# A change to a kernel

A Trainium2 kernel in raw Bass. Each change is traced through the code before it is run; then its result is given, and at the end why.

## The inputs

From the reference program:

~~~python
kernel_name = 'mk_early_fusion_d2_tok_img768_r4_cfbe97'
~~~

The reference program's inputs, by name, type and shape:

~~~text
x: float32 [4, 3, 64, 64]
txt: float32 [4, 128, 192]
L0_tok_W0: float32 [64, 48]
L0_tok_b0: float32 [64]
L0_tok_W1: float32 [64, 192]
L0_tok_b1: float32 [64]
L0_tok_W2: float32 [64, 768]
L0_tok_b2: float32 [64]
L0_tok_Wf: float32 [192, 192]
L0_tok_bf: float32 [192]
L0_tok_idx0: int32 [4096]
L0_tok_idx1: int32 [1024]
L0_tok_idx2: int32 [256]
L0_attn_W_attn: float32 [192, 576]
L0_attn_b_attn: float32 [576]
L0_ffn_phi: float32 [192, 32, 32]
L0_ffn_scale: float32 [1]
L0_ffn_w1: float32 [32, 192, 768]
L0_ffn_b1: float32 [32, 768]
L0_ffn_w2: float32 [32, 768, 192]
L0_ffn_b2: float32 [32, 192]
L1_attn_W_qkv: float32 [192, 576]
L1_attn_b_qkv: float32 [576]
L1_ffn_w1: float32 [768, 192]
L1_ffn_b1: float32 [768]
L1_ffn_w2: float32 [192, 768]
L1_ffn_b2: float32 [192]
~~~

## The kernel

This version passes the check below. Parts that the changes do not touch are left out, as marked.

~~~python
from contextlib import ExitStack
import numpy as np
import concourse.bass as bass
from concourse import mybir
ALU = mybir.AluOpType
ACT = mybir.ActivationFunctionType
AX = mybir.AxisListType
F32 = mybir.dt.float32
BF16 = mybir.dt.bfloat16
I32 = mybir.dt.int32
F32R = mybir.dt.float32r
P = 128
NB = 4
NT = 3
T = NT * P
D = 192
DR = D - P
FC = 96
# ... lines 19 to 23 left out
NE, NS, HID = 32, 32, 768
NC = HID // P
KC = NE * NS // P
EPC = P // NS
RING = 4
HALF = HID // 2
EW = HID + HALF + NC * D
LN_EPS, L2_EPS, TQ_EPS = 1e-5, 1e-12, 1e-5
# ... lines 32 to 35 left out
def steps():
    def normal(layer, b):
        return [("stats", layer, b), ("norm", layer, b)]
    def turn(layer, b, *chunk):
        return [(kind, layer, b, *chunk) for kind in ("turn", "turn_h", "turn_l")]
    def attend(b):
        more = b + 1 < NB
        return [
            ("scores", b, 0), *([("mix", b - 1, NG - 1)] if b else []),
            *(turn(0, b + 1) if 0 < b and more else []), *early[b],
# ... lines 46 to 56 stand in the diff
        ("fuse", 0, 1), ("stats", 0, 0), ("fuse", 1, 1), ("norm", 0, 0), ("stats", 0, 1), ("fuse", 2, 1),
        ("turn_h", 0, 0), ("turn_l", 0, 0), ("turn", 0, 0), ("norm", 0, 1), ("fuse", 3, 1), ("qkv", 0),
        ("qkv_out", 0), ("turn", 0, 1), ("v", 0), ("turn_h", 0, 1), ("turn_l", 0, 1), ("stats", 0, 2),
        *attend(0), *attend(1), *attend(2), *attend(3), ("mix", 3, NG - 1), ("weigh", 0), ("stats", 1, 2),
        ("join", 3)]
    moe = []
    last = NB * NT - 1
    for u in range(NB * NT):
        b, t = divmod(u, NT)
        turns = t == 1 and b < NB - 1
# ... lines 67 to 90 left out
    layer1 = [
# ... lines 92 to 94 left out
        ("combine", 2, 1), *normal(2, 2), ("qkv3", 1), ("v3", 1), ("combine", 3, 0), ("combine", 3, 1),
        ("score", 1), ("turn_h", 2, 2), ("turn", 2, 2), ("turn_l", 2, 2), ("combine", 3, 2), ("stats", 2, 3),
        ("read", 0), ("norm", 2, 3), ("qkv3", 2), ("turn", 2, 3), ("turn_l", 2, 3), ("turn_h", 2, 3),
        ("v3", 2), ("read", 1), ("stats", 3, 0), ("score", 2), ("norm", 3, 0), ("qkv3", 3), ("turn", 3, 0),
        ("turn_l", 3, 0), ("turn_h", 3, 0), ("v3", 3), ("hidden", 0), ("stats", 3, 1), ("score", 3),
        ("norm", 3, 1), ("read", 2), ("stats", 3, 2), *turn(3, 1), ("read", 3), ("norm", 3, 2), ("hidden", 1),
        ("turn", 3, 2), ("turn_h", 3, 2), ("stats", 3, 3), ("turn_l", 3, 2), ("norm", 3, 3), ("down", 0),
        ("hidden", 2), ("turn", 3, 3), ("turn_l", 3, 3), ("turn_h", 3, 3), ("down", 1), ("hidden", 3),
        ("down", 2), ("down", 3)]
    return attention + moe, layer1
# ... lines 105 to 114 stand in the diff
        return [("f2",), ("f1",), ("o2",), ("o1",), ("z2", 0), ("z2", 1), ("z1", 0), ("z1", 1)]
    if kind == "fine":
        return [("f0", *n)]
    if kind == "own":
        return [("o0", *n)]
    if kind == "blend":
        return [("y", *n)]
    if kind == "turn":
        return [("xT", *n, c) for c in range(2)] if len(n) == 2 else [("xT", *n)]
    if kind in ("qkv", "qkv3"):
        return [(kind, *n, m) for m in range(3)]
    if kind in ("v", "v3"):
# ... lines 127 to 144 left out
    if kind in ("score", "read", "hidden", "down"):
        return [(kind, *n, m) for m in range({"score": 2, "hidden": NC}.get(kind, NT))]
    return []
def plan_banks(before, after):
    fixed = {"logits": (0, 1), "cwT": (6, 7), "gamma": (6, 7)}
    use, count, turn = {}, [0] * 8, 0
    for s in before + after:
        for j in jobs_of(s):
# ... lines 153 to 158 left out
            else:
                bank, turn = turn % 8, turn + 1
# ... lines 161 to 163 left out
def build(nc, x0, x1, x2, idx, txt, w0, w1t, w2t, wf, tok_b, bf, interp, ident_in, causal_in,
          decay_in, wa, ba_qk, ba_v, phi_in, scale_in, ew, eb1, eb2, wq, bq_qk, bq_v, fw1, fb1, fw2,
          fb2, out):
    before, after = steps()
    use = plan_banks(before, after)
    with ExitStack() as ctx:
        def sb(name, shape, dt=F32):
            return ctx.enter_context(nc.sbuf_tensor(name, shape, dt))
        def sem(name):
            return ctx.enter_context(nc.semaphore(name))
        h = sb("h", [P, NB, NT, D])
        ident = sb("ident", [P, P])
        causal = sb("causal", [P, NT, P])
        decay = sb("decay", [P, T])
        ones = sb("ones", [P, P])
# ... lines 179 to 182 left out
        scale_c = bias_col[:, 17:18]
# ... lines 184 to 200 left out
        phi_h = sb("phi_h", [P, 2, NE * NS], F32R)
        eb1_s = sb("eb1_s", [P, NE, NC])
        eb2_s = sb("eb2_s", [P, KC, D])
        def region(name, *variants):
            views, most = [], 0
            for n, variant in enumerate(variants):
                with ExitStack() as lot:
                    got, size = [], 0
                    for m, (label, shape, dt) in enumerate(variant):
                        t = lot.enter_context(nc.sbuf_tensor(label or f"{name}_gap{n}_{m}", shape, dt))
                        size += int(np.prod(shape[1:])) * (2 if dt == BF16 else 4)
                        if label:
                            got.append(t[tuple(slice(None) for _ in shape)])
                    views.append(got)
                    most = max(most, size)
            sb(f"{name}_region", [P, most // 4])
            return views
        (xn, xT_h, xT_l, xT_s), (hT, fw_s) = region(
            "x",
            [("xn", [P, 2, NT, D], F32), ("xT_h", [P, 2, T], F32R), ("xT_l", [P, 2, T], F32R),
             ("xT_s", [P, 2, T], F32R)],
            [("hT", [P, 2, NC * P], F32), ("fw_s", [P, 2 * HID], F32)])
# ... lines 223 to 232 stand in the diff
        low_s = [w[:, 0:HID] for w in weights]
# ... lines 234 to 250 stand in the diff
             ("oT", [P, NG, T], F32), (None, [P, 4568], F32), ("v_s", [P, 3, NT, VW], F32)],
            [(None, [P, SLOTS + CWT + 4224], F32), ("wa_h", [P, 2, 3 * D], F32R)],
            [("slotsT", [P, 2, NE, NB, NS], F32), ("cwT", [P, NB, KC, T], F32), ("ex", [P, 2, NE, NS], F32),
             ("dw", [P, 2, NE, NS], F32), ("cw", [P, 2, NE, NS], F32)],
            [(None, [P, SLOTS + CWT], F32), ("eok", [P, KC, NB, D], F32)],
            [("y_out", [P, NB, NT, D], F32), ("v3_h", [P, 3, NT, D], F32R), ("v3_l", [P, 3, NT, D], F32R),
# ... lines 257 to 263 stand in the diff
        def raw(ap):
            return ap.bitcast(F32)
        ps = [ctx.enter_context(nc.psum_tensor(f"ps{k}", [P, 512], F32)) for k in range(8)]
        bank_full = [sem(f"bank_full{k}") for k in range(8)]
        bank_drained = [sem(f"bank_drained{k}") for k in range(8)]
        idx_in, tok_in, txt_in, phi_in_s, tern_in, attn_in, layer1_in = (
            sem(n) for n in ("idx_in", "tok_in", "txt_in", "phi_in", "tern_in", "attn_in", "layer1_in"))
# ... lines 271 to 278 stand in the diff
            sem(n) for n in ("q3_h_ready", "v3_ready", "v3_h_ready", "v3_parts", "sc_ready", "sc_h_ready", "sc_parts",
                             "hid_h_ready"))
        hid_parts = [sem(f"hid_parts{k}") for k in range(2)]
        dve_chain, pool_chain = sem("dve_chain"), sem("pool_chain")
        stats_ready, rstd_ready = ([sem(f"{n}{b}") for b in range(NB)] for n in ("stats_ready", "rstd_ready"))
        xn_ready, xT_h_ready = ([sem(f"{n}{r}") for r in range(2)] for n in ("xn_ready", "xT_h_ready"))
        shifted, exps_ready, rsum_ready, total_ready, dw_ready, cw_ready = (
            sem(n) for n in ("shifted", "exps_ready", "rsum_ready", "total_ready", "dw_ready", "cw_ready"))
        expert_b_in = sem("expert_b_in")
        key_pad = sem("key_pad")
        landed = [sem(f"weights_landed{j}") for j in range(RING)]
        hid_full, hid_done, eo_full, eo_drained = (sem(n) for n in ("hid_full", "hid_done", "eo_full", "eo_drained"))
        h_biased = sem("h_biased")
        out_ready, stored = sem("out_ready"), sem("stored")
        def refill(pe, job):
            bank, n = use[job]
            if n > 1:
                pe.wait_ge(bank_drained[bank], n - 1)
            return ps[bank]
        def filled(inst, job):
            inst.then_inc(bank_full[use[job][0]], 1)
        def await_fill(eng, job):
            bank, n = use[job]
            eng.wait_ge(bank_full[bank], n)
            return ps[bank]
        def drained(inst, job):
            inst.then_inc(bank_drained[use[job][0]], 1)
        def await_drain(eng, job):
            bank, n = use[job]
            eng.wait_ge(bank_drained[bank], n)
        def turn_number(layer, b):
            return (NB * layer + b) // 2 + 1
        def await_xn_free(eng, layer, b):
            n = NB * layer + b - 2
            if n >= 0:
                layer, b = divmod(n, NB)
                await_fill(eng, ("slots", b, 2) if layer == 1 else ("xT", layer, b, 1))
# ... lines 316 to 319 left out
        def _(sp):
            sp.dma_start(idx_s[:, :], idx).then_inc(idx_in, 16)
            sp.dma_start(phi_s, chunked(phi_in)).then_inc(phi_in_s, 16)
            sp.dma_start(scale_c[:, :], scale_in.partition_broadcast(P)).then_inc(phi_in_s, 16)
            sp.dma_start(ident[:, :], ident_in).then_inc(tok_in, 16)
            sp.dma_start(w0_s, w0).then_inc(tok_in, 16)
            sp.dma_start(w1_s, chunked(w1t, FC)).then_inc(tok_in, 16)
            sp.dma_start(w2_s, chunked(w2t, FC)).then_inc(tok_in, 16)
            sp.dma_start(wf_s, chunked(wf, 64)).then_inc(tok_in, 16)
            sp.dma_start(i_s, interp).then_inc(tok_in, 16)
            sp.dma_start(tokb_c[0:64, :], tok_b).then_inc(tok_in, 16)
            sp.dma_start(bias_row[:, 1, :], bf.partition_broadcast(P)).then_inc(tok_in, 16)
            sp.dma_start(h[:, :, NT - 1, :], txt.rearrange("b t d -> t b d")).then_inc(txt_in, 16)
            sp.dma_start(wa_s, chunked(wa)).then_inc(attn_in, 16)
            sp.dma_start(bias_col[:, 18:25], ba_qk).then_inc(attn_in, 16)
            sp.dma_start(bias_row[:, 0, :], ba_v.partition_broadcast(P)).then_inc(attn_in, 16)
            sp.dma_start(causal[:, :, :], causal_in).then_inc(attn_in, 16)
            sp.dma_start(wq_s[:, :, :], chunked(wq)).then_inc(layer1_in, 16)
            sp.dma_start(bqqk_c, bq_qk).then_inc(layer1_in, 16)
            sp.dma_start(bias_row[:, 2, :], bq_v.partition_broadcast(P)).then_inc(layer1_in, 16)
            sp.dma_start(bias_row[:, 3, :], fb2.partition_broadcast(P)).then_inc(layer1_in, 16)
            sp.dma_start(fb1_c[:, :], fb1).then_inc(layer1_in, 16)
            sp.dma_start(decay[:, :], decay_in).then_inc(layer1_in, 16)
            sp.dma_start(eb1_s[:, :, :], eb1).then_inc(expert_b_in, 16)
            for j in range(EPC):
# ... lines 345 to 350 stand in the diff
            for j in range(RING // 2, RING):
                load_expert(j, j)
            sp.dma_start(fw1_s, chunked(fw1)).then_inc(tern_in, 16)
            for e in range(RING, 2 * RING):
                sp.wait_ge(eo_full, e + 1 - RING)
                load_expert(e, e - RING)
            sp.wait_ge(tern1_done, 1)
            sp.dma_start(fw2_s, fw2.rearrange("(c p) n -> p c n", p=P)).then_inc(tern_in, 16)
            with sp.Fori(2, NE // RING) as it:
                for j in range(RING):
                    sp.wait_ge(eo_full, it * RING + (j + 1 - RING))
                    load_expert(it * RING + j, j)
            for b in range(NB):
                for first, n in ((0, NT),) if b < NB - 1 else ((0, 2), (2, 1)):
                    sp.wait_ge(out_ready, NT * b + first + n)
                    sp.dma_start(out[b, P * first:P * (first + n)].rearrange("(t p) d -> p t d", p=P),
                                 y_out[:, b, first:first + n, :]).then_inc(stored, 16)
            sp.wait_ge(stored, 16 * (NB + 1))
        @block.gpsimd
        def _(pool):
            chain = [0]
            def link(inst):
                chain[0] += 1
                inst.then_inc(pool_chain, 1)
                pool.wait_ge(pool_chain, chain[0])
            pool.memset(ones[:, :], 1.0).then_inc(cleared, 1)
# ... lines 377 to 382 left out
            for j in range(8):
                pool.indirect_dma_start(g1[:, j, :, :].rearrange("p b f -> p (b f)"), None, x1,
                                        bass.IndirectOffsetOnAxis(ap=idx_s[:, 32 + j:33 + j], axis=0)
                                        ).then_inc(gathered[1], 16)
            for j in range(32):
                pool.indirect_dma_start(g0[:, j // GP, j % GP, :, :].rearrange("p b f -> p (b f)"), None, x0,
                                        bass.IndirectOffsetOnAxis(ap=idx_s[:, j:j + 1], axis=0)
                                        ).then_inc(gathered[0][j // GP][j % GP // EARLY], 16)
            pool.memset(v_s[:, :, :, D:VW], 0.0).then_inc(cleared, 1)
# ... lines 392 to 397 stand in the diff
                if u >= 2:
                    await_fill(pool, ("cwT", u - 2, 1))
                for v in range(2):
                    some = slice(16 * v, 16 * v + 16)
                    pool.tensor_tensor(dw[:, r, some, :], ex[:, r, some, :],
                                       sm[:, r, 3, some].unsqueeze(2).to_broadcast([P, 16, NS]), ALU.mult
                                       ).then_inc(dw_ready, 1)
                pool.wait_ge(total_ready, u + 1)
                link(pool.tensor_scalar(sm[:, r, 5, :], sm[:, r, 1, :], tot[:, r, 2:3], None, ALU.mult))
# ... lines 407 to 409 left out
            def do_v3(b):
# ... lines 411 to 414 left out
            def do_score(b):
# ... lines 416 to 419 left out
            def do_hidden(b):
                pool.wait_ge(xn_ready[b % 2], NT * turn_number(3, b))
                for t in range(NT):
                    pool.tensor_tensor(h[:, b, t, :], h[:, b, t, :], bias_row[:, 3, :], ALU.add).then_inc(h_biased, 1)
                for m in range(0, NC, 2):
                    pool.wait_ge(hid_h_ready, NC * b + m + 1)
                    pool.tensor_tensor(hid_l[:, b % 2, m, :], act1[:, (NC * b + m) % 4, :],
                                       raw(hid_h[:, b % 2, m, :]), ALU.subtract).then_inc(hid_parts[0], 1)
            def do_key_pad():
# ... lines 429 to 435 stand in the diff
                    table[s[0]](*s[1:])
            do_key_pad()
            for s in after:
                if s[0] in table:
                    table[s[0]](*s[1:])
        @block.scalar
        def _(act):
# ... lines 443 to 452 stand in the diff
                p = await_fill(act, ("o2",))
                drained(act.activation(o2, p[0:64, 0:64].rearrange("e (b n) -> e b n", b=NB), ACT.Identity,
                                       bias=tokb_c[0:64, 2:3]), ("o2",))
                p = await_fill(act, ("o1",))
                drained(act.activation(o1, p[0:64, 0:256].rearrange("e (b n) -> e b n", b=NB), ACT.Identity,
                                       bias=tokb_c[0:64, 1:2]), ("o1",))
                for v in range(2):
                    p = await_fill(act, ("z2", v))
                    drained(act.copy(z_s[64:80, 2 * v:2 * v + 2, :], p[0:16, 0:2 * D].rearrange("n (b d) -> n b d", b=2)),
                            ("z2", v))
                for v in range(2):
                    p = await_fill(act, ("z1", v))
                    drained(act.copy(z_s[0:64, 2 * v:2 * v + 2, :], p[0:64, 0:2 * D].rearrange("n (b d) -> n b d", b=2)),
                            ("z1", v))
            def do_own(v):
                p = await_fill(act, ("o0", v))
                drained(act.activation(o0[:, v, :, :], p[0:64, :].rearrange("e (b n) -> e b n", b=NB),
                                       ACT.Identity, bias=tokb_c[0:64, 0:1]), ("o0", v))
            def do_turn(layer, b, *chunk):
                for c in chunk or range(2):
                    p = await_fill(act, ("xT", layer, b, c))
                    if c == 0:
                        act.copy(xT_h[:, b % 2, :], p[:, 0:T]).then_inc(xT_h_ready[b % 2], 1)
                    else:
                        act.copy(xT_s[0:DR, b % 2, :], p[0:DR, 0:T]).then_inc(xT_h_ready[b % 2], 1)
            def do_qkv_out(b):
                act.wait_ge(attn_in, 64)
                r = b % 2
                p = await_fill(act, ("qkv", b, 0))
                drained(act.activation(q_s[:, r, 0, :], p[:, 0:T], ACT.Identity, bias=baqk_c[:, 0:1]), ("qkv", b, 0))
                p = await_fill(act, ("qkv", b, 1))
                queries, keys = slice(0, DR), slice(DR, P)
                for n, to in enumerate((queries, keys)):
                    act.activation(q_s[to, r, 1, :], p[queries, 0:T], ACT.Identity, bias=baqk_c[queries, 1:2])
                    inst = act.activation(k_s[to, r, 2, :], p[keys, 0:T], ACT.Identity,
                                          bias=some_bias_c[keys, n:n + 1], scale=which_c[keys, n:n + 1])
                drained(inst, ("qkv", b, 1))
            def do_scores(b, g):
                for hd in range(HG * g, HG * g + HG):
                    p = await_fill(act, ("far", b, hd))
                    drained(act.activation(att[:, hd % HG + HG * ((NG * b + g) % 2), 1, :], p[:, 0:T], ACT.Relu,
                                           scale=float(HS) ** -0.5), ("far", b, hd))
            def do_mix(b, g):
                p = await_fill(act, ("mix", b, g))
                if g == 0 and b:
                    await_fill(act, ("join", b - 1, NT - 1))
                drained(act.copy(oT[:, g, :], p[:, 0:T]), ("mix", b, g))
# ... lines 500 to 504 left out
            def do_shares_out(u):
                b, t = divmod(u, NT)
                for v in range(2):
                    p = await_fill(act, ("cwT", u, v))
                    drained(act.copy(cwT[:, b, 4 * v:4 * v + 4, P * t:P * t + P],
                                     p[:, :].rearrange("p (k n) -> p k n", k=4)), ("cwT", u, v))
            def do_slots_out(b):
                for v in range(2):
                    job = ("slots", b, v)
                    p = await_fill(act, job)
                    drained(act.copy(slotsT[:, 0, 16 * v:16 * v + 16, b, :],
                                     p[:, :].rearrange("p (e s) -> p e s", s=NS)), job)
                if b < NB - 1:
                    job = ("slots", b, 2)
                    p = await_fill(act, job)
                    for v in range(2):
                        for rows in (slice(0, DR), slice(DR, P)):
                            inst = act.copy(slotsT[rows, 1, 16 * v:16 * v + 16, b, :],
                                            p[DR * v:DR * v + DR, :].rearrange("p (e s) -> p e s", s=NS))
                    drained(inst, job)
            def do_experts():
                act.wait_ge(expert_b_in, 16 * (EPC + 1))
                def gelu(e, j):
                    act.wait_ge(hid_full, e + 1)
                    for m in range(NC):
                        inst = act.activation(hT[:, j % 2, P * m:P * m + P],
                                              ps[2 * (j % 2) + m // 3][:, P * (m % 3):P * (m % 3) + P], ACT.Gelu,
                                              bias=eb1_s[:, bass.ds(e, 1), m:m + 1].rearrange("p e m -> p (e m)"))
                    inst.then_inc(hid_done, 1)
# ... lines 534 to 536 left out
            def do_qkv3(b):
                act.wait_ge(layer1_in, 96)
                for m in range(3):
                    p = await_fill(act, ("qkv3", b, m))
                    for to, rows, at in (((0, slice(0, P), slice(0, P)),),
# ... lines 542 to 544 left out
                        inst = act.activation(q3_h[rows, b % 2, to, :], p[at, 0:T], ACT.Identity,
                                              bias=bqqk_c[at, m:m + 1])
                    inst.then_inc(q3_h_ready, 1)
            def do_v3(b):
                for t in range(NT):
                    act.wait_ge(v3_ready, NT * b + t + 1)
                    act.copy(v3_h[:, b % 3, t, :], v3[:, t, :]).then_inc(v3_h_ready, 1)
            def do_score(b):
                for v in range(2):
                    act.wait_ge(sc_ready, 2 * b + v + 1)
                    act.copy(sc_h[:, b % 2, v, :], sc[:, v, :]).then_inc(sc_h_ready, 1)
            def do_hidden(b):
                for m in range(NC):
                    p = await_fill(act, ("hidden", b, m))
                    n = NC * b + m
                    if n >= 4:
# ... lines 561 to 567 stand in the diff
            for s in before:
                if s[0] in table:
                    table[s[0]](*s[1:])
            do_experts()
            for s in after:
                if s[0] in table:
                    table[s[0]](*s[1:])
        @block.vector
        def _(dve):
            chain = [0]
            def link(inst):
                chain[0] += 1
                inst.then_inc(dve_chain, 1)
                return chain[0]
# ... lines 582 to 615 stand in the diff
                    link(dve.tensor_reduce(gsum[:, 0:2], fw1_s, AX.X, ALU.add, apply_absolute_value=True))
                    settle()
                    inst = dve.scalar_tensor_tensor(out=gsum[:, 0:1], in0=gsum[:, 1:2], scalar=0.5, in1=gsum[:, 0:1],
                                                    op0=ALU.mult, op1=ALU.add)
                else:
                    inst = dve.tensor_reduce(gsum[:, 2:3], fw2_s, AX.XY, ALU.add, apply_absolute_value=True)
                inst.then_inc(abs_sums, 1)
            def ternary(n):
                job, one, (w, to) = ("gamma", n), slice(n, n + 1), ((fw1_s, tern1), (fw2_s, tern2))[n]
                p = await_fill(dve, job)
                drained(dve.tensor_scalar(gamma[:, one], p[:, 0:1], 1.0 / (D * HID), TQ_EPS, ALU.mult, ALU.add), job)
                await_drain(dve, job)
# ... lines 628 to 635 left out
                if n == 0:
                    dve.nop().then_inc(tern1_done, 1)
            def do_split_wa():
# ... lines 639 to 641 left out
                dve.tensor_tensor(wa_l, wa_s, raw(wa_h), ALU.subtract).then_inc(wa_ready, 1)
            def do_split_wq():
# ... lines 644 to 646 left out
                dve.tensor_tensor(wq_l, wq_s[:, :, :], raw(wq_h), ALU.subtract).then_inc(wq_ready, 1)
            def do_coarse():
                dve.wait_ge(gathered[2], 32)
                dve.tensor_copy(r2.rearrange("p b j f -> p j b f"), g2).then_inc(regrouped, 1)
                dve.wait_ge(gathered[1], 128)
                dve.tensor_copy(r1.rearrange("p b j f -> p j b f"), g1).then_inc(regrouped, 1)
                p = await_fill(dve, ("f2",))
                drained(dve.tensor_copy(f2, p[0:FC, :].rearrange("f (b g n) -> f b g n", b=NB, g=8)), ("f2",))
                p = await_fill(dve, ("f1",))
                drained(dve.tensor_copy(f1, p[0:FC, :].rearrange("f (b g n) -> f b g n", b=NB, g=2)), ("f1",))
            def do_fine(v):
# ... lines 658 to 661 left out
                p = await_fill(dve, ("f0", v))
                drained(dve.tensor_copy(f0[:, v, :], p[0:48, :]), ("f0", v))
            def do_fuse(b, v):
                p = await_fill(dve, ("y", b, v))
                drained(dve.tensor_tensor(h[:, b, v, :], p[:, 0:D], bias_row[:, 1, :], ALU.add), ("y", b, v))
            def do_early_stats(b):
                dve.wait_ge(txt_in, 16)
                await_drain(dve, ("y", b, 0))
                for t in (0, 2):
                    link(dve.bn_stats(st6[:, b, t, :], h[:, b, t, :]))
            def do_stats(layer, b):
# ... lines 673 to 676 left out
                else:
                    kind = {1: "join", 2: "combine", 3: "read"}[layer]
# ... lines 679 to 711 left out
            def do_qkv_out(b):
                dve.wait_ge(attn_in, 64)
                p = await_fill(dve, ("qkv", b, 2))
                for n in range(2):
                    inst = dve.tensor_scalar(k_s[:, b % 2, n, :], p[:, 0:T], baqk_c[:, 2:3], which_c[:, n:n + 1],
# ... lines 717 to 759 left out
            def do_weigh(u):
# ... lines 761 to 769 left out
            def do_slots_out(b):
                if b == NB - 1:
                    job = ("slots", b, 2)
                    p = await_fill(dve, job)
                    for v in range(2):
                        for rows in (slice(0, DR), slice(DR, P)):
                            inst = dve.tensor_copy(slotsT[rows, 1, 16 * v:16 * v + 16, b, :],
                                                   p[DR * v:DR * v + DR, :].rearrange("p (e s) -> p e s", s=NS))
                    drained(inst, job)
            def do_experts():
                dve.wait_ge(expert_b_in, 16 * (EPC + 1))
                dve.nop().then_inc(eo_drained, 2)
                def four(it):
                    for j in range(RING):
                        dve.wait_ge(eo_full, it * RING + j + 1)
                        for b in range(NB):
                            inst = dve.tensor_tensor(
# ... lines 787 to 805 left out
            def do_qkv3(b):
                for m in range(3):
                    job = ("qkv3", b, m)
                    p = await_fill(dve, job)
                    dve.wait_ge(q3_h_ready, 3 * b + m + 1)
                    for low, to, high, at in (((q3_l[:, b % 2, 0, :], slice(0, P), 0, slice(0, P)),),
# ... lines 812 to 814 left out
                        inst = dve.scalar_tensor_tensor(out=low[to, :], in0=p[at, 0:T], scalar=bqqk_c[at, m:m + 1],
                                                        in1=raw(q3_h[at, b % 2, high, :]), op0=ALU.add,
                                                        op1=ALU.subtract)
                    drained(inst, job)
            def do_v3(b):
                for t in range(NT):
                    job = ("v3", b, t)
                    p = await_fill(dve, job)
                    if b:
                        dve.wait_ge(v3_parts, NT * (b - 1) + t + 1)
                    drained(dve.tensor_tensor(v3[:, t, :], p[:, 0:D], bias_row[:, 2, :], ALU.add), job)
                    await_drain(dve, job)
                    dve.nop().then_inc(v3_ready, 1)
            def do_score(b):
                for v in range(2):
                    job = ("score", b, v)
                    p = await_fill(dve, job)
                    if b:
                        dve.wait_ge(sc_parts, 2 * b + v - 1)
                    if v:
                        link(dve.tensor_tensor(sc[:, 1, 0:2 * P], p[:, 0:2 * P], decay[:, 0:2 * P], ALU.mult))
                        inst = dve.tensor_tensor(sc[:, 1, 2 * P:T], p[:, 2 * P:T], decay[:, 0:P], ALU.mult)
                        settle()
                    else:
                        inst = dve.tensor_tensor(sc[:, 0, :], p[:, 0:T], decay[:, :], ALU.mult)
                    drained(inst, job)
                    await_drain(dve, job)
                    dve.nop().then_inc(sc_ready, 1)
# ... lines 843 to 845 left out
            def do_hidden(b):
                for m in range(NC):
                    await_drain(dve, ("hidden", b, m))
                    dve.tensor_copy(hid_h[:, b % 2, m, :], act1[:, (NC * b + m) % 4, :]).then_inc(hid_h_ready, 1)
                    if m % 2:
                        dve.wait_ge(hid_h_ready, NC * b + m + 1)
                        dve.tensor_tensor(hid_l[:, b % 2, m, :], act1[:, (NC * b + m) % 4, :],
                                          raw(hid_h[:, b % 2, m, :]), ALU.subtract).then_inc(hid_parts[1], 1)
            def do_down(b):
                for t in range(NT):
                    job = ("down", b, t)
                    p = await_fill(dve, job)
                    dve.wait_ge(h_biased, NT * b + t + 1)
                    drained(dve.scalar_tensor_tensor(out=y_out[:, b, t, :], in0=p[:, 0:D], scalar=gamma[:, 1:2],
# ... lines 860 to 866 stand in the diff
                     "peak": do_peak, "weigh": do_weigh,
                     "slots_out": do_slots_out, "v": do_v, "v3": do_v3, "combine": do_combine, "qkv3": do_qkv3,
                     "score": do_score, "read": do_read, "hidden": do_hidden, "down": do_down}
            for s in before:
                if s[0] in table:
                    table[s[0]](*s[1:])
            do_experts()
            for s in after:
                if s[0] in table:
                    table[s[0]](*s[1:])
        @block.tensor
        def _(pe):
            def accumulate(o, pairs):
                for n, (lhsT, rhs) in enumerate(pairs):
                    mm = pe.matmul(o, lhsT, rhs, start=(n == 0), stop=(n == len(pairs) - 1))
                return mm
            def split(one, other):
                (ah, al), (bh, bl) = one, other
                return [(ah, bh), (ah, bl), (al, bh)]
            def five_passes(wh, wl, xh, xl, xs):
                return split((wh[:, 0], wl[:, 0]), (xh, xl)) + [(wh[:, 1], xs), (wl[:, 1], xs)]
            def tokens(b, cols):
                return (x[:, b % 2, cols] for x in (xT_h, xT_l, xT_s))
            def flip(pairs):
                return [(x, w) for w, x in pairs]
# ... lines 892 to 908 stand in the diff
                filled(pe.matmul(p[:, 0:1], ones[:, :], gsum[:, 2 * n:2 * n + 1], start=True, stop=True), ("gamma", n))
            def do_coarse():
                pe.wait_ge(tok_in, 16 * 8)
                for n, (job, rows) in enumerate(((("f2",), r2), (("f1",), r1))):
                    pe.wait_ge(regrouped, n + 1)
                    p = refill(pe, job)
                    for b in range(NB):
                        mm = pe.transpose(p[0:FC, P * b:P * b + P], rows[:, b, :, :].rearrange("p j f -> p (j f)"),
                                          ident[:, :])
                    filled(mm, job)
                await_drain(pe, ("f2",))
                p = refill(pe, ("o2",))
                filled(accumulate(p[0:64, 0:64], [(w2_s[:, g, :], f2[:, :, g, :]) for g in range(8)]), ("o2",))
                await_drain(pe, ("f1",))
                p = refill(pe, ("o1",))
                filled(accumulate(p[0:64, 0:256], [(w1_s[:, g, :], f1[:, :, g, :]) for g in range(2)]), ("o1",))
                for n, o, level, name in ((16, o2, 2, "2"), (64, o1, 1, "1")):
                    await_drain(pe, ("o" + name,))
                    for v in range(2):
                        p = refill(pe, ("z" + name, v))
                        for i in range(2):
                            mm = pe.matmul(p[0:n, D * i:D * i + D], o[:, 2 * v + i, :], wf_s[:, level, :],
                                           start=True, stop=True)
                        filled(mm, ("z" + name, v))
            def do_fine(v):
                pe.wait_ge(regrouped, 4 + 2 * v)
                p = refill(pe, ("f0", v))
                for b in range(NB):
                    mm = pe.transpose(p[0:48, P * b:P * b + P], r0[:, v, b, :, :].rearrange("p j f -> p (j f)"),
                                      ident[:, :])
                filled(mm, ("f0", v))
            def do_own(v):
                await_drain(pe, ("f0", v))
                p = refill(pe, ("o0", v))
                filled(pe.matmul(p[0:64, :], w0_s, f0[:, v, :], start=True, stop=True), ("o0", v))
            def do_blend(b, v):
                for i in range(2):
                    await_drain(pe, ("z2", i))
                    await_drain(pe, ("z1", i))
                p = refill(pe, ("y", b, v))
                pe.matmul(p[:, 0:D], i_s[:, P * v:P * v + P], z_s[:, b, :], start=True, stop=False)
            def do_fuse(b, v):
                await_drain(pe, ("o0", v))
                p = ps[use[("y", b, v)][0]]
                filled(pe.matmul(p[:, 0:D], o0[:, v, b, :], wf_s[:, 0, :], start=False, stop=True), ("y", b, v))
            def do_turn(layer, b, *chunk):
                pe.wait_ge(xn_ready[b % 2], NT * turn_number(layer, b))
                for c in chunk or range(2):
                    first, n = ((0, P), (P, DR))[c]
                    p = refill(pe, ("xT", layer, b, c))
                    for t in range(NT):
                        mm = pe.transpose(p[0:n, P * t:P * t + P], xn[:, b % 2, t, first:first + n], ident[:, :])
# ... lines 961 to 980 left out
            def do_v3(b):
                project_v("v3", b, wq_h, wq_l)
            def do_scores(b, g):
# ... lines 984 to 989 left out
                for kind, spans in (("near", ((0, 0, P, 0), (1, P, P, P), (2, 2 * P, P, 2 * P))),
                                    ("far", ((0, P, 2 * P, 0), (1, 2 * P, P, 2 * P)))):
                    banks = [refill(pe, (kind, b, hd)) for hd, _ in heads]
                    for n, (kt, src, width, dst) in enumerate(spans):
                        for p, (hd, rows) in zip(banks, heads):
                            mm = pe.matmul(p[:, dst:dst + width], k_s[rows, r, g, P * kt:P * kt + P],
# ... lines 996 to 999 left out
            def do_mix(b, g):
# ... lines 1001 to 1011 left out
                for n, (kt, far, src, width, dst) in enumerate(spans):
                    for i, hd in enumerate(heads):
                        mm = pe.matmul(p[32 * i:32 * i + 32, dst:dst + width],
# ... lines 1015 to 1018 left out
            def do_join(b):
                for g in range(NG):
                    await_drain(pe, ("mix", b, g))
                for t in range(NT):
                    p = refill(pe, ("join", b, t))
                    for g in range(NG):
                        mm = pe.transpose(p[:, P * g:P * g + P], oT[:, g, P * t:P * t + P], ident[:, :])
# ... lines 1026 to 1039 left out
            def do_slots(u):
                b, t = divmod(u, NT)
                pe.wait_ge(dw_ready, 2 * u + 1)
                weights = [dw[:, u % 2, 16 * v:16 * v + 16, :].rearrange("p e s -> p (e s)") for v in range(2)]
                start, stop = t == 0, t == NT - 1
                for v in range(2):
# ... lines 1046 to 1048 left out
                    mm = pe.matmul(p[:, :], xn[:, b % 2, t, 0:P], weights[v], start=start, stop=stop)
# ... lines 1050 to 1052 left out
                for v in range(2):
                    mm = pe.matmul(p[DR * v:DR * v + DR, :], xn[:, b % 2, t, P:D], weights[v],
# ... lines 1055 to 1057 left out
            def do_shares(u):
                pe.wait_ge(cw_ready, u + 1)
                for v in range(2):
                    p = refill(pe, ("cwT", u, v))
                    for k in range(4):
                        e = EPC * (4 * v + k)
                        mm = pe.transpose(p[:, P * k:P * k + P],
                                          cw[:, u % 2, e:e + EPC, :].rearrange("p e s -> p (e s)"), ident[:, :])
                    filled(mm, ("cwT", u, v))
            def do_experts():
# ... lines 1068 to 1071 left out
                def up(e):
# ... lines 1073 to 1079 left out
                    for i in range(3):
                        for v in range(2):
                            rows = slice(DR * v, DR * v + DR)
                            mm = pe.matmul(o[3 * v + i], high_s[j][rows, P * i:P * i + P],
# ... lines 1084 to 1086 left out
                def down(e):
                    pe.wait_ge(hid_done, e + 1)
                    pe.wait_ge(eo_drained, e + 1)
                    for m in range(NC):
                        mm = pe.matmul(ps[4 + e % 2][:, 0:D], hT[:, e % 2, P * m:P * m + P], ew2_s[e % RING][:, m, :],
# ... lines 1092 to 1100 left out
                pe.wait_ge(eo_drained, NE + 2)
# ... lines 1102 to 1108 left out
            def do_score(b):
                r = b % 2
                for m in range(3):
                    await_drain(pe, ("qkv3", b, m))
# ... lines 1113 to 1137 left out
            def do_hidden(b):
                r = b % 2
                for c in range(2):
                    await_drain(pe, ("xT", 3, b, c))
                for m in range(NC):
                    p = refill(pe, ("hidden", b, m))
                    filled(accumulate(p[:, 0:T], [(tern1[:, c, P * m:P * m + P], x[:, r, :])
                                                  for c, x in ((0, xT_h), (0, xT_l), (1, xT_s))]), ("hidden", b, m))
            def do_down(b):
                for k in range(2):
                    pe.wait_ge(hid_parts[k], NC // 2 * (b + 1))
                for t in range(NT):
# ... lines 1150 to 1156 stand in the diff
                     "qkv3": do_qkv3, "score": do_score, "read": do_read, "hidden": do_hidden, "down": do_down}
            for s in before:
                if s[0] in table:
                    table[s[0]](*s[1:])
            do_experts()
            for s in after:
                if s[0] in table:
                    table[s[0]](*s[1:])
def interpolation(n_in, n_out):
    pos = np.clip((np.arange(n_out, dtype=np.float32) + 0.5) * np.float32(n_in / n_out) - 0.5, 0.0, n_in - 1)
# ... lines 1167 to 1181 left out
def kernel(**inputs):
# ... lines 1183 to 1186 left out
    def table(p):
# ... lines 1188 to 1220 left out
        "ident": np.eye(P, dtype=np.float32), "causal": causal_tiles(), "decay": decay_tiles(),
# ... lines 1222 to 1236 left out
~~~

## The check

Each version is built for the chip and then run in the instruction-level simulator with its race detector on. The run must end, and the outputs must be finite and agree with the reference within bounds. A version can fail by a data race, a semaphore race, a deadlock, NaN or inf, wrong values, a read of memory that it has not written, or a refusal by the build. The simulator fills memory that was never written with NaN and refuses most reads of bytes that still belong to an earlier tile.

## Change 1, to the kernel above

~~~diff
--- before.py
+++ after.py
@@ -46,11 +46,11 @@
             ("scores", b, 1), ("mix", b, 0), *([("join", b - 1)] if b else []),
             *([("qkv", b + 1), ("qkv_out", b + 1)] if more else []), *middle[b],
             ("scores", b, 2), ("mix", b, 1), *([("v", b + 1)] if more else []), *late[b]]
-    early = [[("norm", 0, 2), ("stats", 0, 3)], [], [("norm", 1, 0)], turn(1, 0, 0)]
+    early = [[("norm", 0, 2), ("stats", 0, 3), ("phi_scale",)], [("phi_high",), ("phi_low",)], [("norm", 1, 0)], turn(1, 0, 0)]
     middle = [[], [("norm", 0, 3)], [("stats", 1, 1)], turn(1, 0, 1)]
     late = [[], [("stats", 1, 0)], [], [("norm", 1, 1), ("logits", 0), ("peak", 0)]]
     attention = [
-        ("phi_norms",), ("coarse",), ("fine", 0), ("own", 0), ("phi",),
+        ("phi_norms",), ("coarse",), ("fine", 0), ("own", 0),
         *((kind, b, 0) for b in range(NB) for kind in ("blend", "fuse")),
         *(("blend", b, 1) for b in range(NB)), *(("early_stats", b) for b in range(NB)), ("fine", 1), ("own", 1),
         ("split_wa",),
@@ -105,10 +105,8 @@
 def jobs_of(step):
     kind, *n = step
     n = tuple(n)
-    if kind == "phi":
-        return [("phi", 1), ("phi", 2)]
     if kind == "phi_norms":
-        return [("phi", 0)]
+        return [("phi", v) for v in range(2)]
     if kind == "gamma":
         return [step]
     if kind == "coarse":
@@ -223,10 +221,11 @@
         fw1_s = fw_s.rearrange("p (c n) -> p c n", c=2)
         fw2_s = fw_s[:, 0:NC * D].rearrange("p (c n) -> p c n", c=NC)
         expert = [(f"ew_{j}", [P, EW], F32) for j in range(RING)]
-        weights, (phi_l, wa_l, wa_s), (q3_h, q3_l, wq_h, wq_l) = region(
+        weights, (phi_s, sq, phi_l, wa_l, wa_s), (q3_h, q3_l, wq_h, wq_l) = region(
             "weights",
             expert,
-            [(None, [P, RING // 2 * EW], F32), ("phi_l", [P, 2, NE * NS], F32R),
+            [("phi_s", [P, 2, NE * NS], F32), ("sq", [P, 2, NE * NS], F32),
+             (None, [P, RING // 2 * EW - 4 * NE * NS], F32), ("phi_l", [P, 2, NE * NS], F32R),
              ("wa_l", [P, 2, 3 * D], F32R), ("wa_s", [P, 2, 3 * D], F32)],
             [("q3_h", [P, 2, 4, T], F32R), ("q3_l", [P, 2, 3, T], F32R), ("wq_h", [P, 2, 3 * D], F32R),
              ("wq_l", [P, 2, 3 * D], F32R)])
@@ -234,17 +233,17 @@
         high_s = [w[:, HID:HID + HALF] for w in weights]
         ew2_s = [w[:, HID + HALF:EW].rearrange("p (m d) -> p m d", d=D) for w in weights]
         SLOTS, CWT = 2 * NE * NB * NS, NB * KC * T
-        (prep, (sq, w0_s, w1_s, w2_s, wf_s, i_s), attn, (wa_h,), moe, (eok,),
+        (prep, (w0_s, w1_s, w2_s, wf_s, i_s), attn, (wa_h,), moe, (eok,),
          (y_out, v3_h, v3_l, v3, act1), (sc, sc_h, sc_l, hid_h, hid_l)) = region(
             "main",
-            [("diag", [P, KC, P], F32), ("phi_s", [P, 2, NE * NS], F32), ("ss", [P, KC], F32), ("rt", [P, KC], F32),
-             ("nw", [P, KC], F32), (None, [P, 4 * HID + 2 * NC * D], F32),
+            [("nt", [P, NE * NS], F32), (None, [P, 2 * NE * NS], F32),
+             (None, [P, 4 * HID + 2 * NC * D], F32),
              ("g0", [P, 2, GP, NB, 3], F32), ("g1", [P, 8, NB, 12], F32), ("g2", [P, 2, NB, 48], F32),
              ("r0", [P, 2, NB, GP, 3], F32), ("r1", [P, NB, 8, 12], F32), ("r2", [P, NB, 2, 48], F32),
              ("f0", [48, 2, NB * P], F32), ("f1", [FC, NB, 2, 64], F32), ("f2", [FC, NB, 8, 16], F32),
              ("o0", [64, 2, NB, P], F32), ("o1", [64, NB, 64], F32), ("o2", [64, NB, 16], F32),
              ("z_s", [80, NB, D], F32)],
-            [(None, [P, SLOTS + CWT], F32), ("sq", [P, 2, NE * NS], F32),
+            [(None, [P, SLOTS + CWT], F32), (None, [P, 2 * NE * NS], F32),
              ("w0_s", [48, 64], F32), ("w1_s", [FC, 2, 64], F32), ("w2_s", [FC, 8, 64], F32),
              ("wf_s", [64, 3, D], F32), ("i_s", [80, 256], F32)],
             [("q_s", [P, 2, 2, T], F32), ("k_s", [P, 2, NG, T], F32), ("att", [P, 2 * HG, 2, T], F32),
@@ -257,7 +256,7 @@
              ("v3", [P, NT, D], F32), ("act1", [P, 4, T], F32)],
             [(None, [P, SLOTS], F32), ("sc", [P, 2, T], F32), ("sc_h", [P, 2, 2, T], F32R),
              ("sc_l", [P, 2, 2, T], F32R), ("hid_h", [P, 2, NC, T], F32R), ("hid_l", [P, 2, NC, T], F32R)])
-        (diag, phi_s, ss, rt, nw, g0, g1, g2, r0, r1, r2, f0, f1, f2, o0, o1, o2,
+        (nt, g0, g1, g2, r0, r1, r2, f0, f1, f2, o0, o1, o2,
          z_s) = prep
         q_s, k_s, att, oT, v_s = attn
         slotsT, cwT, ex, dw, cw = moe
@@ -271,8 +270,10 @@
         gathered = [[[sem(f"gathered0_{v}_{k}") for k in range(2)] for v in range(2)], sem("gathered1"), sem("gathered2")]
         regrouped = sem("regrouped")
         cleared = sem("cleared")
-        phi_sq, phi_ss, phi_root, phi_diag, phi_scaled, phi_high, phi_ready = (
-            sem(n) for n in ("phi_sq", "phi_ss", "phi_root", "phi_diag", "phi_scaled", "phi_high", "phi_ready"))
+        norm_sq, rt = sq[:, 0, :], sq[:, 1, :]
+        phi_sq, phi_ss, phi_root, phi_inverse, phi_square, phi_factor, phi_scaled, phi_high, phi_ready = (
+            sem(n) for n in ("phi_sq", "phi_ss", "phi_root", "phi_inverse", "phi_square", "phi_factor", "phi_scaled",
+                             "phi_high", "phi_ready"))
         abs_sums, tern1_done = sem("abs_sums"), sem("tern1_done")
         wa_ready, wq_ready = sem("wa_ready"), sem("wq_ready")
         q3_h_ready, v3_ready, v3_h_ready, v3_parts, sc_ready, sc_h_ready, sc_parts, hid_h_ready = (
@@ -345,6 +346,7 @@
                 sp.dma_start(eb2_s[NS * j:NS * j + NS, :, :], eb2[j].partition_broadcast(NS)).then_inc(expert_b_in, 16)
             def load_expert(e, j):
                 sp.dma_start(weights[j], ew[bass.ds(e, 1)].rearrange("e p n -> p (e n)")).then_inc(landed[j], 16)
+            sp.wait_ge(phi_ready, 1)
             for j in range(RING // 2):
                 load_expert(j, j)
             await_fill(sp, ("logits", NB * NT - 1, 1))
@@ -392,6 +394,13 @@
             def do_stats(layer, b):
                 pool.wait_ge(stats_ready[b], layer + 1)
                 pool.tensor_tensor(rstd[:, b, :], veps[:, b, :], mhalf[:, :], ALU.pow).then_inc(rstd_ready[b], 1)
+            def do_phi_scale():
+                pool.wait_ge(phi_factor, 1)
+                for c in range(2):
+                    pool.tensor_tensor(phi_s[:, c, :], phi_s[:, c, :], norm_sq, ALU.mult).then_inc(phi_scaled, 1)
+            def do_phi_low():
+                pool.wait_ge(phi_high, 1)
+                pool.tensor_tensor(phi_l, phi_s, raw(phi_h[:, :, :]), ALU.subtract).then_inc(phi_ready, 1)
             def do_weigh(u):
                 r = u % 2
                 pool.wait_ge(rsum_ready, u + 1)
@@ -429,7 +438,7 @@
                 pool.wait_ge(eo_drained, NE + 2)
                 pool.memset(q3_l[DR:P, :, 2, :].bitcast(F32), 0.0).then_inc(key_pad, 1)
                 pool.wait_ge(key_pad, 1)
-            table = {"stats": do_stats, "weigh": do_weigh, "v3": do_v3, "score": do_score,
+            table = {"stats": do_stats, "phi_scale": do_phi_scale, "phi_low": do_phi_low, "weigh": do_weigh, "v3": do_v3, "score": do_score,
                      "hidden": do_hidden}
             for s in before:
                 if s[0] in table:
@@ -443,10 +452,12 @@
             def do_phi_norms():
                 act.wait_ge(phi_in_s, 32)
                 act.activation(sq, phi_s, ACT.Square).then_inc(phi_sq, 1)
-                act.wait_ge(phi_ss, 1)
-                act.activation(rt, ss, ACT.Sqrt).then_inc(phi_root, 1)
-            def do_phi():
-                act.wait_ge(phi_scaled, 4)
+                act.wait_ge(phi_ss, 2)
+                act.activation(rt, norm_sq, ACT.Sqrt).then_inc(phi_root, 1)
+                act.wait_ge(phi_inverse, 1)
+                act.activation(nt, rt, ACT.Square).then_inc(phi_square, 1)
+            def do_phi_high():
+                act.wait_ge(phi_scaled, 2)
                 act.copy(phi_h[:, :, :], phi_s).then_inc(phi_high, 1)
             def do_coarse():
                 act.wait_ge(tok_in, 16 * 8)
@@ -561,7 +572,7 @@
                         act.wait_ge(hid_parts[m % 2], n // 2 - 1)
                     drained(act.activation(act1[:, (NC * b + m) % 4, :], p[:, 0:T], ACT.Gelu, bias=fb1_c[:, m:m + 1],
                                            scale=gamma[:, 0:1]), ("hidden", b, m))
-            table = {"phi_norms": do_phi_norms, "phi": do_phi, "coarse": do_coarse, "own": do_own,
+            table = {"phi_norms": do_phi_norms, "phi_high": do_phi_high, "coarse": do_coarse, "own": do_own,
                      "turn_h": do_turn, "qkv_out": do_qkv_out, "scores": do_scores, "mix": do_mix, "peak": do_peak,
                      "shares_out": do_shares_out, "slots_out": do_slots_out, "v3": do_v3,
                      "qkv3": do_qkv3, "score": do_score, "hidden": do_hidden}
@@ -582,34 +593,22 @@
             def settle(n=None):
                 dve.wait_ge(dve_chain, n or chain[0])
             def do_phi_norms():
-                p = await_fill(dve, ("phi", 0))
-                drained(dve.tensor_scalar(ss, p[:, 0:KC], L2_EPS * L2_EPS, None, ALU.max), ("phi", 0))
-                await_drain(dve, ("phi", 0))
-                dve.nop().then_inc(phi_ss, 1)
+                for v in range(2):
+                    p = await_fill(dve, ("phi", v))
+                    drained(dve.tensor_scalar(norm_sq[:, 512 * v:512 * v + 512], p[:, :], L2_EPS * L2_EPS, None, ALU.max),
+                            ("phi", v))
+                for v in range(2):
+                    await_drain(dve, ("phi", v))
+                dve.nop().then_inc(phi_ss, 2)
                 dve.wait_ge(phi_root, 1)
-                link(dve.reciprocal(rt, rt))
+                dve.reciprocal(rt, rt).then_inc(phi_inverse, 1)
+                dve.wait_ge(phi_square, 1)
+                link(dve.tensor_tensor(nt, nt, norm_sq, ALU.mult))
                 settle()
-                link(dve.tensor_tensor(nw, rt, rt, ALU.mult))
+                link(dve.tensor_scalar(nt, nt, -0.5, 1.5, ALU.mult, ALU.add))
                 settle()
-                link(dve.tensor_tensor(nw, nw, ss, ALU.mult))
-                settle()
-                link(dve.tensor_scalar(nw, nw, -0.5, 1.5, ALU.mult, ALU.add))
-                settle()
-                link(dve.scalar_tensor_tensor(out=nw, in0=rt, scalar=scale_c, in1=nw, op0=ALU.mult, op1=ALU.mult))
-                settle()
-                dve.wait_ge(tok_in, 16 * 8)
-                dve.tensor_tensor(diag, ident[:, :].unsqueeze(1).to_broadcast([P, KC, P]),
-                                  nw.unsqueeze(2).to_broadcast([P, KC, P]), ALU.mult).then_inc(phi_diag, 1)
-            def do_phi():
-                for v in range(2):
-                    p = await_fill(dve, ("phi", 1 + v))
-                    for c in range(2):
-                        part = phi_s[:, c, 512 * v:512 * v + 512]
-                        inst = dve.tensor_tensor(part, part, p[:, :], ALU.mult).then_inc(phi_scaled, 1)
-                    dve.wait_ge(phi_scaled, 2 * (v + 1))
-                    dve.nop().then_inc(bank_drained[use[("phi", 1 + v)][0]], 1)
-                dve.wait_ge(phi_high, 1)
-                dve.tensor_tensor(phi_l, phi_s, raw(phi_h[:, :, :]), ALU.subtract).then_inc(phi_ready, 1)
+                dve.scalar_tensor_tensor(out=norm_sq, in0=rt, scalar=scale_c, in1=nt, op0=ALU.mult, op1=ALU.mult
+                                         ).then_inc(phi_factor, 1)
             def abs_sum(n):
                 dve.wait_ge(tern_in, 16 * (n + 1))
                 if n == 0:
@@ -860,7 +859,7 @@
                                                      in1=h[:, b, t, :], op0=ALU.mult, op1=ALU.add), job)
                     await_drain(dve, job)
                     dve.nop().then_inc(out_ready, 1)
-            table = {"phi_norms": do_phi_norms, "phi": do_phi,
+            table = {"phi_norms": do_phi_norms,
                      "coarse": do_coarse, "fine": do_fine, "fuse": do_fuse, "split_wa": do_split_wa,
                      "split_wq": do_split_wq, "early_stats": do_early_stats, "stats": do_stats,
                      "norm": do_norm, "turn_l": do_turn, "qkv_out": do_qkv_out, "scores": do_scores, "join": do_join,
@@ -892,17 +891,10 @@
             def do_phi_norms():
                 pe.wait_ge(cleared, 2)
                 pe.wait_ge(phi_sq, 1)
-                p = refill(pe, ("phi", 0))
-                for k in range(KC):
-                    mm = accumulate(p[:, k:k + 1], [(sq[0:n, c, P * k:P * k + P], ones[0:n, 0:1])
-                                                    for c, n in enumerate((P, DR))])
-                filled(mm, ("phi", 0))
-            def do_phi():
-                pe.wait_ge(phi_diag, 1)
-                for v in range(2):
-                    p = refill(pe, ("phi", 1 + v))
-                    filled(pe.matmul(p[:, :], ones[:, :], diag[:, 4 * v:4 * v + 4, :].rearrange("p k n -> p (k n)"),
-                                     start=True, stop=True), ("phi", 1 + v))
+                for v in range(2):
+                    p = refill(pe, ("phi", v))
+                    filled(accumulate(p[:, :], [(ones[0:n, :], sq[0:n, c, 512 * v:512 * v + 512])
+                                                for c, n in enumerate((P, DR))]), ("phi", v))
             def do_gamma(n):
                 pe.wait_ge(abs_sums, n + 1)
                 p = refill(pe, ("gamma", n))
@@ -1150,7 +1142,7 @@
                     p = refill(pe, ("down", b, t))
                     filled(accumulate(p[:, 0:D], [(x[:, b % 2, m, P * t:P * t + P], tern2[:, m, :])
                                                   for m in range(NC) for x in (hid_h, hid_l)]), ("down", b, t))
-            table = {"phi_norms": do_phi_norms, "phi": do_phi, "coarse": do_coarse,
+            table = {"phi_norms": do_phi_norms, "coarse": do_coarse,
                      "fine": do_fine, "own": do_own, "blend": do_blend, "fuse": do_fuse, "turn": do_turn,
                      "qkv": do_qkv, "scores": do_scores, "mix": do_mix, "join": do_join, "logits": do_logits,
                      "slots": do_slots, "shares": do_shares, "v": do_v, "v3": do_v3, "combine": do_combine,
~~~

### Trace

1. Hunks in diff order.
   - Step list: `("phi",)` goes. `phi_scale` enters `early[0]`; `phi_high` and `phi_low` enter `early[1]`.
   - `jobs_of`: `phi_norms` yields ("phi",0) and ("phi",1). Three phi PSUM jobs become two.
   - `weights` region: `phi_s` and `sq` take the front of the old gap.
   - `main` region: `nt` replaces `diag`; `ss`, `rt` and `nw` go; `phi_s` and `sq` become gaps.
   - Semaphores: `norm_sq` and `rt` are views of `sq`; `phi_inverse`, `phi_square` and `phi_factor` are new.
   - SP: `sp.wait_ge(phi_ready, 1)` precedes experts 0 and 1.
   - Pool: scaling and the `phi_l` subtraction arrive.
   - ACT: Sqrt on [128,1024], an extra Square, and the `phi_h` copy moved later.
   - DVE: a wide chain; `do_phi` and a `tok_in` wait leave.
   - PE: ones-by-`sq` matmuls of 512 columns.

2. Space and offsets of `weights`, in fp32 words. EW = 768+384+1152 = 2304, so four experts take 9216. Variant 1 is 2048+2048+(4608-4096)+2048+1152+1152 = 8960, as before, and `phi_l` still starts at 4608. `phi_s` is 0..2047 and `sq` is 2048..4095, which lie under `weights[0]` (0..2303) and `weights[1]` (2304..4607). `weights[2]` and `weights[3]` load after the logits wait, as before.

3. Can experts 0 and 1 overwrite live `phi_s` or `sq`? The only `phi_ready` increment is on Pool's `phi_l` subtraction, the last reader of `phi_s`. It waited on `phi_high`, so the ACT copy is done, and that copy waited on `phi_scaled` 2, so both Pool multiplies reading `norm_sq` are done. They waited on `phi_factor`, which covers the last read of `rt`. The SP wait closes both buffers.

4. Does that SP wait close a cycle? Every small load, down to `eb2`, is issued above it. Pool reaches `phi_low` after its gathers, early stats steps and `phi_scale`; none of these needs an expert weight. The step list puts `phi_high`, ACT's step, before `phi_low`. No cycle.

5. `main` offsets. `nt` covers 0..1023, as `diag` did. 1024+2048+5376 = 8448 places `g0` there, 24 words below the old 8472. The token buffers shift down by 24 and the second variant's `w0_s` keeps its offset, since `(None, [P, 2 * NE * NS])` replaces `sq`. GP, HG and VW sit on omitted lines. With 32 gathers in two halves GP = 16, and the four 32-row blocks in `mix` suggest HG = 4. Then `v_s` starts at 1536+2304+6144+1152+4568 = 15704, and `z_s` now ends at 8448+2304+2048+512+1024+256+64+768 = 15424.

6. That sum disagrees with sizes fixed by the shapes if f0, f1 and f2 are counted apart: f0 = 1024, f1 = 512, f2 = 512, together 2048, as used. So 15424 stands, against 15448 before the edit. Both are under 15704, so Pool's early `memset` of `v_s` stays clear.

7. Can ACT's `q_s` write (0..1535) meet a live `nt`? The last reader is the DVE instruction producing `phi_factor`. `qkv_out(0)` waits for PE fills built from `xT`, which depend on DVE norms issued after that read. The Trainium skill calls the VectorE queue strict FIFO, and `settle()` stands before the final read. That read belongs to an instruction ahead of the bn_stats, norm and copy instructions whose semaphores gate the chain. This is the longest implicit order.

8. First trips on `sq`. PE v=0 reads columns 0..511 of both chunks, and DVE then writes `norm_sq[:, 0:512]` after the ("phi",0) fill. PE v=1 reads 512..1023, which is disjoint. ACT overwrites chunk 1 with `rt` only after `phi_ss` reaches 2, hence after both fills and both drains. The `nop` adds 2 at once behind two `await_drain` calls, so no partial value can release ACT.

9. Is each DVE read-after-write waited on? `norm_sq` was awaited through the drains. `rt` after `reciprocal` is covered by `phi_inverse`, ACT's Square, then `phi_square`. The two `nt` updates use `link` and `settle()`. The last instruction overwrites `norm_sq`, whose DVE reader was settled and whose ACT reader ended at `phi_root`.

10. Arithmetic. `rt` = 1/sqrt(s), `nt` = rt², then 1.5-0.5·rt²·s, then rt·scale·nt: the old correction, now replicated down the partitions by the ones matmul. With s at least 1e-24, fp32 stays finite. Chunk 1 sums only 64 rows through `ones[0:n, :]`, as before.

11. Removed waits. DVE's `tok_in` 128 guarded `ident`, no longer read there. Does `do_fuse` lose cover for `bias_row[:, 1, :]`? PE waits `tok_in` 16*8 in `do_coarse` before any y fill, so the order passes through that fill. `scale_c` is covered by ACT's `phi_in_s` 32, then `phi_sq`, then the fills. `phi_ready` moved to Pool with the same count of 1.

12. Banks in the visible rotation: phi 0,1; coarse 2..7,0,1; f0,0 at 2; o0,0 at 3; y(b,0) 4..7; y(b,1) 0..3; f0,1 at 4; o0,1 at 5; xT(0,0) 6,7; qkv 0,1,2. Does any job land on an open y(b,1) group before its fuse? f0,1, o0,1 and xT(0,0) avoid 0..3, and qkv comes after all four fuses. Rotating jobs from the first blend on move by one bank against the old plan.

13. Does the shift hurt against fixed banks 0,1,6,7? Logits 0 is followed by `peak` 0, and mix and join are drained by their own steps. `refill` waits on count n-1 of whichever bank is assigned. The rule for moe turns and slots is on omitted lines 153 to 158, so its detail stays unread.

14. Legality. The matmuls write one 2 KiB bank in fp32. Pool touches only SBUF, so the PSUM prohibition is respected. `phi_l` as F32R output on Pool matches `hid_l` in `do_hidden`. Pool's reread of scaled `phi_s` is ordered by `phi_scaled` and `phi_high`, which satisfies the skill's warning that consecutive Pool instructions are no barrier.

15. Pool rewrites `phi_s` in place only after `phi_factor`, itself after ACT's first Square. `phi_h` and `phi_l` complete in `early[1]`, long before logits 0 in `late[3]`.

16. Weighing: no printed line yields a fault. The riskiest new access is the expert DMA over `phi_s` and `sq`, closed by `sp.wait_ge(phi_ready, 1)`. The residual risk is the one-bank rotation meeting the omitted bank rules. The forecast is a pass.

Verdict before the run: it passes the check (chance of passing: 84 in 100).

### Result

The version passed the check.

## Why change 1 passed

A near version read memory that it had not written, or went out of bounds:

~~~text
RuntimeError: Attempt to read data for sbuf tensor nt (id: 54) accessed memory that's potentially conflicting with
  - q_s (line 208, 
~~~

From that version to this one:

~~~diff
--- before.py
+++ after.py
@@ -398,5 +398,5 @@
                 pool.wait_ge(phi_factor, 1)
                 for c in range(2):
-                    pool.tensor_tensor(phi_s[:, c, :], phi_s[:, c, :], nt, ALU.mult).then_inc(phi_scaled, 1)
+                    pool.tensor_tensor(phi_s[:, c, :], phi_s[:, c, :], norm_sq, ALU.mult).then_inc(phi_scaled, 1)
             def do_phi_low():
                 pool.wait_ge(phi_high, 1)
@@ -608,5 +608,5 @@
                 link(dve.tensor_scalar(nt, nt, -0.5, 1.5, ALU.mult, ALU.add))
                 settle()
-                dve.scalar_tensor_tensor(out=nt, in0=rt, scalar=scale_c, in1=nt, op0=ALU.mult, op1=ALU.mult
+                dve.scalar_tensor_tensor(out=norm_sq, in0=rt, scalar=scale_c, in1=nt, op0=ALU.mult, op1=ALU.mult
                                          ).then_inc(phi_factor, 1)
             def abs_sum(n):
~~~

The place where this could most easily have broken is the home of the replicated norm factor. `nt` fills words 0..1023 of the main region, and `q_s` fills words 0..1535. ACT writes `q_s` in `("qkv_out", 0)`, which is listed before `*attend(0)`. Pool's `("phi_scale",)` sits in `early[0]`, inside that call, and no printed wait holds `q_s` back for Pool.

In the near version DVE wrote the factor with `out=nt` and Pool read `nt`. Its message names a read of `nt` that conflicts with `q_s`. The reader is likely Pool's multiply, since the differing lines are only that operand and DVE's output.

This version writes `out=norm_sq`, and Pool reads `norm_sq`. `norm_sq` is `sq[:, 0, :]`, words 2048..3071 of the weights region, under `weights[0]` and `weights[1]`. Those are loaded only after `sp.wait_ge(phi_ready, 1)`. The wait is met by Pool's `phi_l` subtraction, which follows `phi_high` and, through ACT, `phi_scaled` at 2.

The last reader of `nt` is now DVE's `phi_factor` instruction. It stands ahead of the DVE norm work that feeds the first qkv.

The deciding rule comes from the code and the message: a buffer that shares bytes must have its last reader, on whichever engine, ordered before the next owner's write.

The trace in hindsight. The forecast was right. Step 7 decided it, by making the DVE instruction the last reader of `nt`. Step 3 adds that the Pool multiplies read `norm_sq`, released by `phi_ready`. Step 16 ranked the expert DMA as riskiest, while the near run broke at `nt` under `q_s`.

Steps 5 and 6 are false in the sum. "8448+2304+2048+512+1024+256+64+768" counts `f1` or `f2` a second time, since 2048 already holds 1024+512+512. The end is 14912, and 14936 before the edit, not "15424" and "15448". The bound of 15704 still holds.

That bound takes HG = 4 from left-out lines. Steps 12 and 13 rest on the unseen part of `plan_banks`; the pass settles the one-bank shift for the simulator only. A chip was not run.

To carry over. When a change moves work to another engine and later in the step list, find for each operand the last reader on any engine and the next buffer sharing its bytes, then name the wait that orders them. A scratch buffer safe for the early engine may already be overwritten when the late one reads it.
